# A change to a kernel

A Trainium2 kernel in raw Bass. Each change is traced through the code before it is run; then its result is given, and at the end why.

## The inputs

From the reference program:

~~~python
kernel_name = 'mk_metaformer_d1_conv_nchw768_r4_ed4381'
~~~

The reference program's inputs, by name, type and shape:

~~~text
x: float32 [8, 192, 16, 16]
L0_conv_Wq: float32 [192, 192]
L0_conv_Wk: float32 [192, 192]
L0_conv_Wv: float32 [192, 192]
L0_conv_Wo_w: float32 [192, 192]
L0_conv_Wo_b: float32 [192]
L0_conv_rel_pos_bias: float32 [12, 225]
L0_conv_rel_coords: int32 [64, 64]
L0_ffn_gate_w: float32 [192, 6]
L0_ffn_gate_b: float32 [6]
L0_ffn_w1: float32 [6, 192, 768]
L0_ffn_b1: float32 [6, 768]
L0_ffn_w2: float32 [6, 768, 192]
L0_ffn_b2: float32 [6, 192]
~~~

## The kernel

This version passes the check below. Parts that the changes do not touch are left out, as marked.

~~~python
import concourse.bass as bass
from concourse import mybir
from contextlib import ExitStack
import numpy as np
B, C, IMG = 8, 192, 16
WIN = 8
L = WIN * WIN
NH, HD = 12, 16
P = 128
N = B * IMG * IMG
NT = N // P
CH = C // 2
PAIRS = CH // (2 * HD)
E, F = 6, 768
FT = F // P
NREL = (2 * WIN - 1) ** 2
CAP = N + P
PADROW = E * CAP
NBLK = (2 * N + E * (P - 1)) // P
ROW = C + 2
SKIP = 1 << 20
REST = C - P
NCH = 2 * E
HW_F = F // 2
RC = 512
NSTEP = L * L // RC
NLOAD = 10
_at = {}
_n = 0
for _name, _w in (("ident", P), ("before", P), ("parity", 2), ("experts", 2 * E), ("region", E),
# ... lines 31 to 33 left out
NCONST = _n
def constants():
    c = np.zeros((P, NCONST), np.float32)
    p = np.arange(P)
    def put(name, v):
        a, b = _at[name]
        c[:, a:b] = v
# ... lines 41 to 43 left out
    put("experts", np.tile(np.arange(E), 2)[None, :])
# ... lines 45 to 52 left out
def program(nc, x, wqT, wkT, wvT, woT, wo_b, relT, coords, gate_w, gate_b, w1, b1, w2, b2,
# ... lines 54 to 56 left out
    ALU, ACT, AX = mybir.AluOpType, mybir.ActivationFunctionType, mybir.AxisListType
    NEG = -3.0e38
    bias_d = nc.dram_tensor("bias_d", [NH, L * L], f32, kind="Internal").ap()
    routed = nc.dram_tensor("routed", [PADROW + P, ROW], f32, kind="Internal").ap()
    made = nc.dram_tensor("made", [2 * N, C], f32, kind="Internal").ap()
    with ExitStack() as ctx:
        def sb(name, shape, dt=f32):
            return ctx.enter_context(nc.sbuf_tensor(name, shape, dt))
        def sem(name):
            return ctx.enter_context(nc.semaphore(name))
        cst = sb("cst", [P, NCONST])
        places = sb("places", [P, 2 * NT + 1], i32)
        wq, wk, wv = (sb(n, [CH, 2, C]) for n in ("wq", "wk", "wv"))
        wo = sb("wo", [CH + 1, 2, C])
        gw = sb("gw", [CH + 1, 2, E])
        w1h, w1m, w1l = (sb(n, [P, E, F], f32r) for n in ("w1h", "w1m", "w1l"))
# ... lines 73 to 77 left out
        bias = sb("bias", [P, NH, L])
        ones = sb("ones", [P, P], bf16)
        earlier = sb("earlier", [P, P], bf16)
# ... lines 81 to 99 left out
        xin = sb("xin", [CH, 2, P])
        xpad = sb("xpad", [P, ROW])
        xn = xpad[:, 0:C]
        xnT = sb("xnT", [CH, 2, P])
        qT = sb("qT", [CH, 2, P])
        kbd = sb("kbd", [CH, 2, 2, 2, L])
        vbd = [sb(f"vbd{n}", [P, 2, NH // 2, 2, HD + 1]) for n in range(2)]
        prob = [sb(f"prob{n}", [P, NH, L]) for n in range(2)]
        pT = sb("pT", [P, NH // 2, P])
        hid = pT[:, :, :].rearrange("p a b -> p (a b)")
        oT = sb("oT", [CH + 1, 2, P])
        rmax = sb("rmax", [P, NH])
        inv = sb("inv", [P, NH])
        osb = sb("osb", [P, C])
# ... lines 114 to 116 left out
        row = [[sb(f"row{n}{k}", [P, ROW]) for k in range(2)] for n in range(2)]
        rowin = [row[n][0] for n in range(2)]
        yrow = [row[n][1] for n in range(2)]
        xlT = sb("xlT", [CH + 1, 2, P])
# ... lines 121 to 125 left out
        cnt = [sb(f"cnt{n}", [P, E], bf16) for n in range(2)]
        seen = sb("seen", [P, E], bf16)
# ... lines 128 to 148 left out
        bank = [ctx.enter_context(nc.psum_tensor(f"bank{n}", [P, 512], f32)) for n in range(4)]
        up_ps = ctx.enter_context(nc.psum_tensor("up_ps", [P, 4, 512], f32))
        s_ps = up_ps[:, 0:3, 0:2 * P]
        bank7 = up_ps[:, 3, :]
        def banks_pT(t):
            a, b = (up_ps[:, 0, :], up_ps[:, 1, :]) if t.last() else (bank7, bank[3])
            return a[:, 0:3 * P], b[:, 0:3 * P]
        def bank_o(t):
            return up_ps[:, 2, :] if t.last() else bank[1]
        ident = cst[:, slice(*_at["ident"])]
        before = cst[:, slice(*_at["before"])]
# ... lines 160 to 163 left out
        twice = cst[:, slice(*_at["twice"])]
        s_const, s_bload = sem("s_const"), sem("s_bload")
        s_crd = [sem("s_crd0"), sem("s_crd1")]
        s_xin = sem("s_xin")
# ... lines 168 to 170 left out
        s_hot, s_bmm, s_bev, s_bias = (sem(n) for n in ("s_hot", "s_bmm", "s_bev", "s_bias"))
        s_bout = [sem("s_bout0"), sem("s_bout1")]
        s_hi, s_lo = sem("s_hi"), sem("s_lo")
        (p_x, p_xn, p_qk, p_v, p_s, p_pT, p_o, p_oT, p_y, p_xl, p_gate, p_pos) = (
            sem(n) for n in ("p_x", "p_xn", "p_qk", "p_v", "p_s", "p_pT", "p_o", "p_oT", "p_y", "p_xl", "p_gate", "p_pos"))
        a_qk, a_exp, a_pT, a_xn, a_xl, a_row, a_o, a_v = (
            sem(n) for n in ("a_qk", "a_exp", "a_pT", "a_xn", "a_xl", "a_row", "a_o", "a_v"))
        v_max, v_sub, v_x, v_mv, v_xn, v_inv, v_o = (
            sem(n) for n in ("v_max", "v_sub", "v_x", "v_mv", "v_xn", "v_inv", "v_o"))
        v_sc, v_top, v_topi, v_topf, v_pick, v_cnt = (
            sem(n) for n in ("v_sc", "v_top", "v_topi", "v_topf", "v_pick", "v_cnt"))
        v_y, v_st2, v_mv2, v_xl, v_pos, v_sp, v_sf, v_slot, v_seen = (
            sem(n) for n in ("v_y", "v_st2", "v_mv2", "v_xl", "v_pos", "v_sp", "v_sf", "v_slot", "v_seen"))
# ... lines 184 to 195 left out
        FIRST, LAST = -2, NT + 2
        LOOP_A, LOOP_B = 2, NT // 2 - 1
        class Tile:
            def __init__(self, i, d):
                self.n, self.par, self.fixed = 2 * i + d, d % 2, isinstance(i, int)
                self.pair = i + d // 2
            def there(self, ahead=0):
                return not self.fixed or 0 <= self.n + ahead < NT
            def last(self):
                return self.fixed and self.n == NT - 1
            def after(self, k):
                return not self.fixed or self.n >= k
        def wait_apart(eng, semaphore, value):
            eng.wait_ge(semaphore, value)
            eng.sem_inc(s_apart, 1)
        def windows(ap):
            return ap.rearrange("p (i w j) -> p w i j", i=WIN, w=2)
        def windowed(ap):
            return ap.rearrange("p (w i j) -> p w i j", w=2, i=WIN)
        w2_v = w2.rearrange("e (k f p) n -> (e k) p f n", k=2, p=P)
# ... lines 216 to 219 left out
        def pad_rows(eng, first):
            eng.wait_ge(g_dst, 3)
            eng.wait_ge(v_tab, 2)
            for e in range(first, E, 2):
                at = eng.value_load(pad_i[0:1, e:e + 1], min_val=e * CAP, max_val=e * CAP + N)
                eng.dma_start(routed[bass.ds(at, P), :], xpad[:, :]).then_inc(s_pad, 16)
        @block.sync
        def _(sp):
            def load_x(t):
                if not t.there():
                    return
                if t.after(1):
                    sp.wait_ge(p_x, t.n)
                sp.dma_start(xin[:, :, :], x_v[bass.ds(t.pair, 1), :, :, t.par * P:(t.par + 1) * P]
                             .rearrange("b p k n -> (b p) k n")).then_inc(s_xin, 16)
# ... lines 235 to 247 left out
            def load_bias(half):
                for n in range(2):
                    sp.wait_ge(s_bout[n], 16 * (NSTEP // 4) * (half + 1))
                a, b = half * L // 2, (half + 1) * L // 2
                for w in range(2):
                    sp.dma_start(bias[w * L + a:w * L + b, :, :],
                                 bias_d.rearrange("h (l m) -> l h m", l=L)[a:b, :, :]).then_inc(s_bias, 16)
# ... lines 255 to 264 left out
            def slot_(i, r):
                load_x(Tile(i, r + 3))
                load_chunk(i, r)
# ... lines 268 to 288 left out
            def load_rows(b, par):
                if not isinstance(b, int) or b >= 2:
                    sp.wait_ge(v_ring, b - 1)
                at = sp.value_load(off_i[0:1, bass.ds(b, 1)], min_val=0, max_val=PADROW)
                sp.dma_start(rowin[par][:, :], routed[bass.ds(at, P), :]).then_inc(s_rowin[par], 16)
# ... lines 294 to 309 left out
        def _(pool):
            def rstd_of(t, ready, mv_, veps_, rstd_, g_v, g_r, eps):
                if not t.there():
                    return
                wait_apart(pool, ready, t.n + 1)
                pool.tensor_scalar(veps_[:, :], mv_[:, 1:2], eps, None, ALU.add).then_inc(g_v, 1)
                pool.wait_ge(g_v, t.n + 1)
                pool.tensor_tensor(rstd_[:, :], veps_[:, :], half_neg[:, :], ALU.pow).then_inc(g_r, 1)
            def slot_(i, r):
                rstd_of(Tile(i, r - 2), v_mv2, mv2, veps2, rstd2, g_ve2, g_rs2, 1e-5)
                rstd_of(Tile(i, r + 2), v_mv, mv, veps, rstd, g_ve, g_rs, 1e-6)
                c = 2 * i + r - 1
                if not isinstance(i, int) or 0 <= c < NCH:
                    pool.wait_ge(s_hi, c + 1)
                    n = (P, REST)[1 - r]
                    pool.tensor_tensor((w1l, w1e)[1 - r][0:n, bass.ds(i - 1 + r, 1), :].rearrange("p a f -> p (a f)"),
                                       raw1[1 - r][0:n, :],
                                       (w1h, w1m)[1 - r][0:n, bass.ds(i - 1 + r, 1), :].rearrange("p a f -> p (a f)")
                                       .bitcast(f32), ALU.subtract)
                    pool.tensor_tensor(w2s[:, bass.ds(c * (FT // 2), FT // 2), C:2 * C], raw2[1 - r][:, :, :],
                                       w2s[:, bass.ds(c * (FT // 2), FT // 2), 0:C].bitcast(f32),
                                       ALU.subtract).then_inc(s_lo, 1)
                t = Tile(i, r - 3)
                if t.there():
                    pool.wait_ge(a_row, t.n + 1)
                    wait_apart(pool, v_slot, t.n + 1)
                    for k in range(2):
                        pool.indirect_dma_start(
                            out=routed[:, :], out_offset=bass.IndirectOffsetOnAxis(ap=slot[t.par][:, k:k + 1], axis=0),
                            in_=row[t.par][k][:, :], in_offset=None).then_inc(s_scat[t.par], 16)
            pool.wait_ge(s_set, 1)
            for s in range(FIRST, 2 * LOOP_A):
# ... lines 342 to 346 left out
            for s in range(NCH, NT):
                slot_(s // 2, s % 2)
            pool.wait_ge(p_xn, NT)
            pool.memset(xpad[:, :], 0.0).then_inc(g_dst, 1)
            pool.wait_ge(g_dst, 1)
# ... lines 352 to 355 left out
            def store_rows(b, par):
                wait_apart(pool, v_yrow, b + 1)
                pool.indirect_dma_start(
                    out=made[:, :], out_offset=bass.IndirectOffsetOnAxis(ap=dest[par][:, :], axis=0),
                    in_=yrow[par][:, 0:C], in_offset=None, bounds_check=bound, oob_is_err=False).then_inc(s_made[par], 16)
            with pool.Fori(0, NBLK // 2) as i:
                store_rows(2 * i, 0)
# ... lines 363 to 366 left out
        def _(act):
            act.dma_start(cst[:, :], const_d).then_inc(s_const, 16)
            act.dma_start(relraw[:, 0, :], relT[0:P, :]).then_inc(s_const, 16)
            act.dma_start(relraw[0:NREL - P, 1, :], relT[P:NREL, :]).then_inc(s_const, 16)
            act.dma_start(places[:, :], place_d).then_inc(s_bload, 16)
            for w_sb, w_dr in ((wq, wqT), (wk, wkT), (wv, wvT), (wo, woT), (gw, gate_w)):
                act.dma_start(w_sb[0:CH, :, :], w_dr.rearrange("(k p) n -> p k n", p=CH)).then_inc(s_bload, 16)
            act.dma_start(wo[CH:CH + 1, 1, :], wo_b.unsqueeze(0)).then_inc(s_bload, 16)
            act.dma_start(gw[CH:CH + 1, 1, :], gate_b.unsqueeze(0)).then_inc(s_bload, 16)
            act.dma_start(b1raw, b1).then_inc(s_bload, 16)
            act.dma_start(b2raw, b2).then_inc(s_bload, 16)
            def bias_out(n):
                act.wait_ge(s_bmm, n + 1)
                if n >= 2:
                    act.wait_ge(s_bout[n % 2], 16 * (n // 2))
                act.activation(bT[n % 2], bank[2 + n % 2][0:NH, :], ACT.Copy).then_inc(s_bev, 1)
                act.wait_ge(s_bev, n + 1)
                act.dma_start(bias_d[:, n * RC:(n + 1) * RC], bT[n % 2]).then_inc(s_bout[n % 2], 16)
            for n in range(NSTEP // 2):
                bias_out(n)
            def slot_(i, r):
                t = Tile(i, r - 1)
                if t.there():
                    act.wait_ge(p_pT, t.n + 1)
                    if t.after(1):
                        act.wait_ge(p_o, t.n)
                    act.activation(pT[:, 0:3, :], banks_pT(t)[0].rearrange("p (a b) -> p a b", a=3), ACT.Copy)
                    act.activation(pT[:, 3:6, :], banks_pT(t)[1].rearrange("p (a b) -> p a b", a=3), ACT.Copy).then_inc(a_pT, 1)
                t = Tile(i, r - 2)
                if t.there():
                    act.wait_ge(p_xl, t.n + 1)
                    if t.after(1):
                        act.wait_ge(p_gate, t.n)
                    act.activation(xlT[0:CH, :, :], bank7[0:CH, 0:2 * P].rearrange("p (k n) -> p k n", k=2),
                                   ACT.Copy).then_inc(a_xl, 1)
                t = Tile(i, r)
                if t.there():
                    act.wait_ge(v_sub, t.n + 1)
                    p3 = prob[t.par][:, :, :]
                    act.activation(p3, p3, ACT.Exp).then_inc(a_exp, 1)
                t = Tile(i, r + 1)
                if t.there():
                    act.wait_ge(p_qk, t.n + 1)
                    if t.after(1):
                        act.wait_ge(p_s, t.n)
                    act.activation(qT[:, :, :], bank[2][0:CH, 0:2 * P].rearrange("p (k n) -> p k n", k=2),
                                   ACT.Copy, scale=float(HD) ** -0.5)
                    for h in range(2):
                        ins = act.activation(kbd[:, :, :, h, :],
                                             bank[2][0:CH, 2 * P:4 * P].rearrange("p (k w m) -> p k w m", k=2, w=2),
                                             ACT.Copy, scale=parity[0:CH, h:h + 1])
                    ins.then_inc(a_qk, 1)
                t = Tile(i, r - 1)
                if t.there():
                    act.wait_ge(p_oT, t.n + 1)
                    if t.after(1):
                        act.wait_ge(p_y, t.n)
                    for k in range(2):
                        ins = act.activation(windows(oT[0:CH, k, :]), windowed(bank_o(t)[0:CH, k * P:(k + 1) * P]), ACT.Copy)
                    ins.then_inc(a_o, 1)
                t = Tile(i, r + 2)
                if t.there():
                    act.wait_ge(p_xn, t.n + 1)
                    if t.after(1):
                        act.wait_ge(p_v, t.n)
                    for k in range(2):
                        ins = act.activation(windowed(xnT[:, k, :]), windows(bank[0][0:CH, k * P:(k + 1) * P]), ACT.Copy)
                    ins.then_inc(a_xn, 1)
                t = Tile(i, r - 2)
                if t.there():
                    if t.after(2):
                        act.wait_ge(s_scat[t.par], 32 * t.pair)
                    act.activation(row[t.par][1][:, 0:C], row[t.par][0][:, 0:C], ACT.Copy).then_inc(a_row, 1)
                t = Tile(i, r + 1)
                if t.there():
                    act.wait_ge(p_v, t.n + 1)
                    if t.after(2):
                        act.wait_ge(p_o, t.n - 1)
                    for h in range(2):
                        for w in range(2):
                            ins = act.activation(
                                vbd[t.par][h * L:(h + 1) * L, w, :, h, 0:HD],
                                bank[3][w * L:(w + 1) * L, 0:C].rearrange("p (j h d) -> p j h d", h=2, d=HD)[:, :, h, :], ACT.Copy)
                    ins.then_inc(a_v, 1)
                c = 2 * i + r
                if not isinstance(i, int) or 0 <= c < NCH:
                    act.wait_ge(s_raw[r], (32 + 16 * r) * (i + 1))
                    act.activation((w1h, w1m)[r][:, bass.ds(i, 1), :].rearrange("p a f -> p (a f)"), raw1[r][:, :], ACT.Copy)
                    act.activation(w2s[:, bass.ds(c * (FT // 2), FT // 2), 0:C], raw2[r][:, :, :],
                                   ACT.Copy).then_inc(s_hi, 1)
            slot_(-1, 0)
            for n in range(NSTEP // 2, NSTEP):
# ... lines 459 to 469 left out
            def gelu(b):
                act.wait_ge(p_up, b + 1)
                if not isinstance(b, int) or b >= 1:
                    act.wait_ge(p_hT, b)
                act.activation(hid.rearrange("p (n c) -> p n c", n=2), up_ps[:, 0:2, 0:HW_F], ACT.Gelu).then_inc(a_gelu, 1)
            def hi(b):
                act.wait_ge(p_hT, b + 1)
                if not isinstance(b, int) or b >= 1:
                    act.wait_ge(p_dn, b)
                for n in range(2):
                    act.activation(hTh[:, 3 * n:3 * n + 3, :], up_ps[:, 2 + n, 0:3 * P].rearrange("p (a b) -> p a b", a=3),
                                   ACT.Copy).then_inc(a_hi, 1)
            def ylow_(b):
                act.wait_ge(p_dn, b + 1)
                if not isinstance(b, int) or b >= 1:
                    act.wait_ge(v_yrow, b)
                act.activation(ylow[:, :], bank[1][:, C:2 * C], ACT.Copy).then_inc(a_ylow, 1)
            gelu(0)
            hi(0)
# ... lines 489 to 496 left out
            for b in range(B):
                act.wait_ge(p_z, 2 * b + 2)
                act.activation(oc[b], bank[2 + b % 2][0:CH, :].rearrange("p (k n) -> p k n", k=2),
                               ACT.Copy).then_inc(a_z, 1)
        @block.vector
        def _(dve):
# ... lines 503 to 526 left out
            def one_hots(n):
                dve.wait_ge(s_crd[n % 2], 16 * (n // 2 + 1))
                if n >= 2:
                    dve.wait_ge(s_bmm, n - 1)
                for k in range(2):
                    ins = dve.tensor_scalar(hot[n % 2][:, k, :], crd[n % 2], relrow[:, k:k + 1], None, ALU.is_equal)
                ins.then_inc(s_hot, 1)
# ... lines 534 to 673 left out
            def then(ins):
                step[0] += 1
                ins.then_inc(v_tab, 1)
                dve.wait_ge(v_tab, step[0])
# ... lines 678 to 708 left out
            def x_parts(b, par):
                dve.wait_ge(p_bx, b + 1)
                if not isinstance(b, int) or b >= 1:
                    dve.wait_ge(p_up, b)
                first, rest = bank[0][:, 0:P], bank[0][0:REST, P:2 * P]
                dve.tensor_copy(xh, first)
                dve.tensor_copy(xe[0:REST, :], rest)
                dve.tensor_copy(xm[0:REST, :], rest).then_inc(v_bxh, 1)
                dve.tensor_copy(ring[:, bass.ds(b, 1)], rowin[par][:, C:C + 1].bitcast(i32)).then_inc(v_ring, 1)
                dve.wait_ge(v_bxh, b + 1)
                dve.tensor_tensor(xl, first, xh.bitcast(f32), ALU.subtract)
                dve.tensor_tensor(xm[REST:P, :], rest, xm[0:REST, :].bitcast(f32), ALU.subtract).then_inc(v_bx, 1)
            def lo(b):
                for n in range(2):
                    dve.wait_ge(a_hi, 2 * b + n + 1)
                    dve.tensor_tensor(hTl[:, 3 * n:3 * n + 3, :], up_ps[:, 2 + n, 0:3 * P].rearrange("p (a b) -> p a b", a=3),
                                      hTh[:, 3 * n:3 * n + 3, :].bitcast(f32), ALU.subtract).then_inc(v_lo, 1)
            def y_out(b, par, turn):
                dve.wait_ge(a_ylow, b + 1)
                if not isinstance(b, int) or b >= 2:
                    dve.wait_ge(s_made[par], 16 * turn)
                dve.wait_ge(v_ring, b + 1)
                dve.tensor_copy(dest[par][:, :], ring[:, bass.ds(b, 1)])
                dve.tensor_tensor(yrow[par][:, 0:C], bank[1][:, 0:C], ylow[:, :], ALU.add).then_inc(v_yrow, 1)
            x_parts(0, 0)
            x_parts(1, 1)
            def blk(b, par, turn):
                lo(b)
                if not isinstance(b, int) or b + 2 < NBLK:
                    x_parts(b + 2, par)
                y_out(b, par, turn)
# ... lines 740 to 746 left out
            def gated(t, k):
                if k == 0:
                    if t % 2 == 0:
                        dve.wait_ge(s_back[t // 2], 16)
                    if t >= 4:
                        dve.wait_ge(p_z, t - 3)
                else:
                    dve.wait_ge(v_z1, t + 1)
                dve.scalar_tensor_tensor(out=z[t % 4], in0=back[:, t, k * C:(k + 1) * C], scalar=gates[:, k, t:t + 1],
                                         in1=z[t % 4] if k else ytok[:, t, :], op0=ALU.mult,
                                         op1=ALU.add).then_inc(v_z if k else v_z1, 1)
            dve.wait_ge(v_gate, 3)
            for t in range(0, NT, 2):
# ... lines 760 to 763 left out
        def _(pe):
            def mm(o, a, b_, start=True, stop=True):
                return pe.matmul(o, a, b_, start=start, stop=stop)
            def gather(n):
                pe.wait_ge(s_hot, n + 1)
                if n >= 2:
                    pe.wait_ge(s_bev, n - 1)
                for k, rows in ((0, P), (1, NREL - P)):
                    for part in (relh, rell):
                        ins = mm(bank[2 + n % 2][0:NH, :], part[0:rows, k, :], hot[n % 2][0:rows, k, :],
                                 start=(k == 0 and part is relh), stop=(k == 1 and part is rell))
                ins.then_inc(s_bmm, 1)
            def position(t, part):
                if not t.there():
                    return
                if t.fixed and t.n == 0:
                    pe.wait_ge(s_bias, 64)
                if t.after(1):
                    pe.wait_ge(v_sub, t.n)
                for j in part:
                    mm(s_ps[:, j, :], ident,
                       bias[:, :, :].rearrange("p (k j h) m -> p k j (h m)", k=2, j=PAIRS)[:, :, j, :])
            def exponentials(t):
                if not t.there():
                    return
                pe.wait_ge(a_exp, t.n + 1)
                if t.last():
                    pe.wait_ge(v_sub, NT)
                if t.after(1) and not t.last():
                    pe.wait_ge(a_pT, t.n)
                if t.after(2) and not t.last():
                    pe.wait_ge(v_pos, t.n - 1)
                if t.there(1):
                    pe.wait_ge(a_v, t.n + 2)
                for j in range(NH // 2):
                    o = banks_pT(t)[j // 3][:, (j % 3) * P:(j % 3 + 1) * P]
                    ins = pe.transpose(o, prob[t.par][:, 2 * j:2 * j + 2, :], ident)
                ins.then_inc(p_pT, 1)
            def slot_(i, r):
                t = Tile(i, r)
                if t.there():
                    pe.wait_ge(a_qk, t.n + 1)
                    for half in range(2):
                        for w in range(2):
                            for j in range(PAIRS):
                                ins = pe.matmul(s_ps[w * L:(w + 1) * L, j, half * P:(half + 1) * P],
                                                qT[32 * j:32 * j + 32, half, w * L:(w + 1) * L],
                                                kbd[32 * j:32 * j + 32, half, w, :, :], start=False, stop=True,
                                                skip_group_check=True)
                    ins.then_inc(p_s, 1)
                t = Tile(i, r + 2)
                if t.there():
                    pe.wait_ge(s_xin, 16 * (t.n + 1))
                    if t.after(1):
                        pe.wait_ge(a_xn, t.n)
                    for k in range(2):
                        ins = pe.transpose(bank[0][:, k * CH:(k + 1) * CH], xin[:, k, :], ident[0:CH, 0:CH])
                    ins.then_inc(p_x, 1)
                if not Tile(i, r - 1).last():
                    exponentials(Tile(i, r - 1))
                t = Tile(i, r + 1)
                if t.there():
                    pe.wait_ge(a_xn, t.n + 1)
                    if t.after(1):
                        pe.wait_ge(a_qk, t.n)
                    for n, w_sb in enumerate((wq, wk)):
                        for half in range(2):
                            for k in range(2):
                                ins = mm(bank[2][0:CH, (2 * n + half) * P:(2 * n + half + 1) * P],
                                         w_sb[:, k, half * CH:(half + 1) * CH], xnT[:, k, :], start=k == 0, stop=k == 1)
                    ins.then_inc(p_qk, 1)
                t = Tile(i, r - 1)
                if t.there():
                    pe.wait_ge(a_pT, t.n + 1)
                    pe.wait_ge(a_v, t.n + 1)
                    if t.after(1) and not t.last():
                        pe.wait_ge(v_y, t.n)
                    for j in range(NH // 2):
                        for w in range(2):
                            ins = mm(bank_o(t)[w * L:(w + 1) * L, j * 2 * (HD + 1):(j + 1) * 2 * (HD + 1)],
                                     pT[:, j, w * L:(w + 1) * L], vbd[t.par][:, w, j, :, :])
                    ins.then_inc(p_o, 1)
                t = Tile(i, r - 2)
                if t.there():
                    pe.wait_ge(v_xl, t.n + 1)
                    if t.there(1):
                        pe.wait_ge(a_pT, t.n + 2)
                    else:
                        pe.wait_ge(v_pos, t.n)
                    for k in range(2):
                        ins = pe.transpose(bank7[0:CH, k * P:(k + 1) * P], row[t.par][0][:, k * CH:(k + 1) * CH], ident)
                    ins.then_inc(p_xl, 1)
                t = Tile(i, r + 1)
                if t.there():
                    if t.after(2):
                        pe.wait_ge(a_pT, t.n - 1)
                    elif t.n == 1:
                        pe.wait_ge(a_v, 1)
                    for k in range(2):
                        ins = mm(bank[3][:, 0:C], xnT[:, k, :], wv[:, k, :], start=k == 0, stop=k == 1)
                    ins.then_inc(p_v, 1)
                position(Tile(i, r + 1), range(1))
                t = Tile(i, r - 1)
                if t.there():
                    pe.wait_ge(v_o, t.n + 1)
                    for k in range(2):
                        ins = pe.transpose(bank_o(t)[0:CH, k * P:(k + 1) * P], osb[:, k * CH:(k + 1) * CH], ident)
                    ins.then_inc(p_oT, 1)
                t = Tile(i, r + 2)
                if t.there():
                    pe.wait_ge(v_xn, t.n + 1)
                    pe.wait_ge(v_x, t.n + 1)
                    for k in range(2):
                        ins = pe.transpose(bank[0][0:CH, k * P:(k + 1) * P], xn[:, k * CH:(k + 1) * CH], ident)
                    ins.then_inc(p_xn, 1)
                t = Tile(i, r - 2)
                if t.there():
                    pe.wait_ge(a_xl, t.n + 1)
                    for k in range(2):
                        ins = mm(bank7[:, 0:E], xlT[0:CH + k, k, :], gw[0:CH + k, k, :], start=k == 0, stop=k == 1)
                    ins.then_inc(p_gate, 1)
                position(Tile(i, r + 1), range(1, PAIRS))
                if Tile(i, r).last():
                    exponentials(Tile(i, r))
                t = Tile(i, r - 1)
                if t.there():
                    pe.wait_ge(a_o, t.n + 1)
                    for k in range(2):
                        ins = mm(bank_o(t)[:, 0:C], oT[0:CH + k, k, :], wo[0:CH + k, k, :], start=k == 0, stop=k == 1)
                    ins.then_inc(p_y, 1)
                t = Tile(i, r - 2)
                if t.there():
                    pe.wait_ge(v_cnt, t.n + 1)
                    if t.after(1):
                        pe.wait_ge(v_seen, t.n)
                    mm(bank7[:, 0:E], earlier[:, :], cnt[t.par][:, :], stop=False)
                    mm(bank7[:, 0:E], ones[:, :], seen[:, :], start=False).then_inc(p_pos, 1)
            pe.wait_ge(s_rel, 2)
            pe.wait_ge(s_set, 2)
            for n in range(NSTEP // 2):
# ... lines 904 to 907 left out
            pe.wait_ge(s_bev, NSTEP)
            pe.wait_ge(s_bload, 16 * NLOAD)
            slot_(-1, 1)
            for s in range(0, 2 * LOOP_A):
# ... lines 912 to 915 left out
            for s in range(2 * LOOP_B, LAST):
                slot_(s // 2, s % 2)
            pe.wait_ge(v_seen, NT)
            mm(bank[0][:, 0:E], ones[:, :], seen[:, :]).then_inc(p_tot, 1)
            def expert(b):
                return pe.value_load(exp_i[0:1, bass.ds(b, 1)], min_val=0, max_val=E - 1)
            def rows_in(b, par, done):
                pe.wait_ge(s_rowin[par], done)
                if not isinstance(b, int) or b >= 1:
                    pe.wait_ge(v_bx, b)
                pe.transpose(bank[0][:, 0:P], rowin[par][:, 0:P], ident)
                ins = pe.transpose(bank[0][0:REST, P:2 * P], rowin[par][:, P:C], ident)
                ins.then_inc(p_bx, 1)
            def up(b, e):
                pe.wait_ge(v_bx, b + 1)
                if not isinstance(b, int) or b >= 1:
                    pe.wait_ge(a_gelu, b)
                products = [(xh, w1h, P), (xl, w1h, P), (xh, w1l, P), (xm, w1m, P), (xe, w1e, REST + 2)]
                for n in range(2):
                    for k, (part, w_sb, rows) in enumerate(products):
                        w_e = w_sb[0:rows, :, :].rearrange("p a f -> p (a f)")[:, bass.ds(e * F + n * HW_F, HW_F)]
                        ins = mm(up_ps[:, n, 0:HW_F], part[0:rows, :], w_e, start=k == 0, stop=k == len(products) - 1)
                ins.then_inc(p_up, 1)
            def hidT(b):
                pe.wait_ge(a_gelu, b + 1)
                if not isinstance(b, int) or b >= 1:
                    pe.wait_ge(v_lo, 2 * b)
                for f in range(FT):
                    ins = pe.transpose(up_ps[:, 2 + f // 3, (f % 3) * P:(f % 3 + 1) * P], hid[:, f * P:(f + 1) * P], ident)
                ins.then_inc(p_hT, 1)
            def down(b, e):
                if not isinstance(b, int) or b >= 1:
                    pe.wait_ge(v_yrow, b)
                at2 = e * (FT * 2 * C)
                w2f = w2s[:, :, :].rearrange("p a c -> p (a c)")
                for f in range(FT):
                    if f % 3 == 0:
                        pe.wait_ge(v_lo, 2 * b + f // 3 + 1)
                    mm(bank[1][:, 0:2 * C], hTh[:, f, :], w2f[:, bass.ds(at2 + f * 2 * C, 2 * C)], start=f == 0, stop=False)
                    mm(bank[1][:, 0:C], hTl[:, f, :], w2f[:, bass.ds(at2 + f * 2 * C, C)], start=False, stop=False)
                mm(bank[1][:, 0:C], ones2[:, :], b2r[:, bass.ds(e * C, C)], start=False, stop=True).then_inc(p_dn, 1)
            pe.wait_ge(v_tab, 12)
            pe.wait_ge(s_lo, NCH)
# ... lines 959 to 963 left out
            def blk(b, par, nxt, done):
                hidT(b)
                if nxt >= 1:
                    up(b + 1, expert(b + 1))
                if nxt >= 2:
                    rows_in(b + 2, par, done)
                down(b, expert(b))
# ... lines 971 to 985 left out
_OUT = ((B, C, IMG, IMG), "float32")
def kernel(x, L0_conv_Wq, L0_conv_Wk, L0_conv_Wv, L0_conv_Wo_w, L0_conv_Wo_b, L0_conv_rel_pos_bias,
# ... lines 988 to 999 left out
    args = [nc.dram_tensor(n, a.shape, mybir.dt.from_np(a.dtype), kind="ExternalInput").ap() for n, a in arrays.items()]
    args.append(nc.dram_tensor("out_0", _OUT[0], mybir.dt.from_np(np.dtype(_OUT[1])), kind="ExternalOutput").ap())
# ... lines 1002 to 1005 left out
~~~

## The check

Each version is built for the chip and then run in the instruction-level simulator with its race detector on. The run must end, and the outputs must be finite and agree with the reference within bounds. A version can fail by a data race, a semaphore race, a deadlock, NaN or inf, wrong values, a read of memory that it has not written, or a refusal by the build. The simulator fills memory that was never written with NaN and refuses most reads of bytes that still belong to an earlier tile.

## Change 1, to the kernel above

~~~diff
--- before.py
+++ after.py
@@ -24,7 +24,7 @@
 HW_F = F // 2
 RC = 512
 NSTEP = L * L // RC
-NLOAD = 10
+NLOAD = 13
 _at = {}
 _n = 0
 for _name, _w in (("ident", P), ("before", P), ("parity", 2), ("experts", 2 * E), ("region", E),
@@ -66,7 +66,7 @@
             return ctx.enter_context(nc.semaphore(name))
         cst = sb("cst", [P, NCONST])
         places = sb("places", [P, 2 * NT + 1], i32)
-        wq, wk, wv = (sb(n, [CH, 2, C]) for n in ("wq", "wk", "wv"))
+        wq, wk, wv = (sb(n, [P, 2, C]) for n in ("wq", "wk", "wv"))
         wo = sb("wo", [CH + 1, 2, C])
         gw = sb("gw", [CH + 1, 2, E])
         w1h, w1m, w1l = (sb(n, [P, E, F], f32r) for n in ("w1h", "w1m", "w1l"))
@@ -100,7 +100,7 @@
         xin = sb("xin", [CH, 2, P])
         xpad = sb("xpad", [P, ROW])
         xn = xpad[:, 0:C]
-        xnT = sb("xnT", [CH, 2, P])
+        xnT = sb("xnT", [P, 2, P])
         qT = sb("qT", [CH, 2, P])
         kbd = sb("kbd", [CH, 2, 2, 2, L])
         vbd = [sb(f"vbd{n}", [P, 2, NH // 2, 2, HD + 1]) for n in range(2)]
@@ -149,9 +149,10 @@
         bank = [ctx.enter_context(nc.psum_tensor(f"bank{n}", [P, 512], f32)) for n in range(4)]
         up_ps = ctx.enter_context(nc.psum_tensor("up_ps", [P, 4, 512], f32))
         s_ps = up_ps[:, 0:3, 0:2 * P]
+        v_ps = bank[3][:, 2 * P:2 * P + C]
         bank7 = up_ps[:, 3, :]
         def banks_pT(t):
-            a, b = (up_ps[:, 0, :], up_ps[:, 1, :]) if t.last() else (bank7, bank[3])
+            a, b = (up_ps[:, 0, :], up_ps[:, 1, :]) if t.last() else (bank7, bank[1])
             return a[:, 0:3 * P], b[:, 0:3 * P]
         def bank_o(t):
             return up_ps[:, 2, :] if t.last() else bank[1]
@@ -171,8 +172,8 @@
         s_hot, s_bmm, s_bev, s_bias = (sem(n) for n in ("s_hot", "s_bmm", "s_bev", "s_bias"))
         s_bout = [sem("s_bout0"), sem("s_bout1")]
         s_hi, s_lo = sem("s_hi"), sem("s_lo")
-        (p_x, p_xn, p_qk, p_v, p_s, p_pT, p_o, p_oT, p_y, p_xl, p_gate, p_pos) = (
-            sem(n) for n in ("p_x", "p_xn", "p_qk", "p_v", "p_s", "p_pT", "p_o", "p_oT", "p_y", "p_xl", "p_gate", "p_pos"))
+        (p_x, p_xn, p_qkv, p_s, p_pT, p_o, p_oT, p_y, p_xl, p_gate, p_pos) = (
+            sem(n) for n in ("p_x", "p_xn", "p_qkv", "p_s", "p_pT", "p_o", "p_oT", "p_y", "p_xl", "p_gate", "p_pos"))
         a_qk, a_exp, a_pT, a_xn, a_xl, a_row, a_o, a_v = (
             sem(n) for n in ("a_qk", "a_exp", "a_pT", "a_xn", "a_xl", "a_row", "a_o", "a_v"))
         v_max, v_sub, v_x, v_mv, v_xn, v_inv, v_o = (
@@ -369,7 +370,10 @@
             act.dma_start(relraw[:, 0, :], relT[0:P, :]).then_inc(s_const, 16)
             act.dma_start(relraw[0:NREL - P, 1, :], relT[P:NREL, :]).then_inc(s_const, 16)
             act.dma_start(places[:, :], place_d).then_inc(s_bload, 16)
-            for w_sb, w_dr in ((wq, wqT), (wk, wkT), (wv, wvT), (wo, woT), (gw, gate_w)):
+            for w_sb, w_dr, half in ((wq, wqT, 0), (wk, wkT, 1), (wv, wvT, 0)):
+                act.dma_start(w_sb[:, 0, :], w_dr[0:P, :]).then_inc(s_bload, 16)
+                act.dma_start(w_sb[half * REST:(half + 1) * REST, 1, :], w_dr[P:C, :]).then_inc(s_bload, 16)
+            for w_sb, w_dr in ((wo, woT), (gw, gate_w)):
                 act.dma_start(w_sb[0:CH, :, :], w_dr.rearrange("(k p) n -> p k n", p=CH)).then_inc(s_bload, 16)
             act.dma_start(wo[CH:CH + 1, 1, :], wo_b.unsqueeze(0)).then_inc(s_bload, 16)
             act.dma_start(gw[CH:CH + 1, 1, :], gate_b.unsqueeze(0)).then_inc(s_bload, 16)
@@ -406,14 +410,14 @@
                     act.activation(p3, p3, ACT.Exp).then_inc(a_exp, 1)
                 t = Tile(i, r + 1)
                 if t.there():
-                    act.wait_ge(p_qk, t.n + 1)
+                    act.wait_ge(p_qkv, t.n + 1)
                     if t.after(1):
                         act.wait_ge(p_s, t.n)
                     act.activation(qT[:, :, :], bank[2][0:CH, 0:2 * P].rearrange("p (k n) -> p k n", k=2),
                                    ACT.Copy, scale=float(HD) ** -0.5)
                     for h in range(2):
                         ins = act.activation(kbd[:, :, :, h, :],
-                                             bank[2][0:CH, 2 * P:4 * P].rearrange("p (k w m) -> p k w m", k=2, w=2),
+                                             bank[3][0:CH, 0:2 * P].rearrange("p (k w m) -> p k w m", k=2, w=2),
                                              ACT.Copy, scale=parity[0:CH, h:h + 1])
                     ins.then_inc(a_qk, 1)
                 t = Tile(i, r - 1)
@@ -428,9 +432,11 @@
                 if t.there():
                     act.wait_ge(p_xn, t.n + 1)
                     if t.after(1):
-                        act.wait_ge(p_v, t.n)
-                    for k in range(2):
-                        ins = act.activation(windowed(xnT[:, k, :]), windows(bank[0][0:CH, k * P:(k + 1) * P]), ACT.Copy)
+                        act.wait_ge(p_qkv, t.n)
+                    act.activation(windowed(xnT[:, 0, :]), windows(bank[0][:, 0:P]), ACT.Copy)
+                    for h in range(2):
+                        ins = act.activation(windowed(xnT[h * REST:(h + 1) * REST, 1, :]), windows(bank[0][0:REST, P:2 * P]),
+                                             ACT.Copy)
                     ins.then_inc(a_xn, 1)
                 t = Tile(i, r - 2)
                 if t.there():
@@ -439,14 +445,14 @@
                     act.activation(row[t.par][1][:, 0:C], row[t.par][0][:, 0:C], ACT.Copy).then_inc(a_row, 1)
                 t = Tile(i, r + 1)
                 if t.there():
-                    act.wait_ge(p_v, t.n + 1)
+                    act.wait_ge(p_qkv, t.n + 1)
                     if t.after(2):
                         act.wait_ge(p_o, t.n - 1)
                     for h in range(2):
                         for w in range(2):
                             ins = act.activation(
                                 vbd[t.par][h * L:(h + 1) * L, w, :, h, 0:HD],
-                                bank[3][w * L:(w + 1) * L, 0:C].rearrange("p (j h d) -> p j h d", h=2, d=HD)[:, :, h, :], ACT.Copy)
+                                v_ps[w * L:(w + 1) * L, :].rearrange("p (j h d) -> p j h d", h=2, d=HD)[:, :, h, :], ACT.Copy)
                     ins.then_inc(a_v, 1)
                 c = 2 * i + r
                 if not isinstance(i, int) or 0 <= c < NCH:
@@ -781,8 +787,9 @@
                 if t.after(1):
                     pe.wait_ge(v_sub, t.n)
                 for j in part:
-                    mm(s_ps[:, j, :], ident,
-                       bias[:, :, :].rearrange("p (k j h) m -> p k j (h m)", k=2, j=PAIRS)[:, :, j, :])
+                    half = slice(j % 2 * L, (j % 2 + 1) * L)
+                    mm(s_ps[:, j, :], twice[half, :],
+                       bias[:, :, :].rearrange("p (k j h) m -> p k j (h m)", k=2, j=PAIRS)[half, :, j, :])
             def exponentials(t):
                 if not t.there():
                     return
@@ -793,111 +800,125 @@
                     pe.wait_ge(a_pT, t.n)
                 if t.after(2) and not t.last():
                     pe.wait_ge(v_pos, t.n - 1)
-                if t.there(1):
-                    pe.wait_ge(a_v, t.n + 2)
+                if t.after(1) and not t.last():
+                    pe.wait_ge(v_y, t.n)
                 for j in range(NH // 2):
                     o = banks_pT(t)[j // 3][:, (j % 3) * P:(j % 3 + 1) * P]
                     ins = pe.transpose(o, prob[t.par][:, 2 * j:2 * j + 2, :], ident)
                 ins.then_inc(p_pT, 1)
+            def scores(t):
+                if not t.there():
+                    return
+                pe.wait_ge(a_qk, t.n + 1)
+                for half in range(2):
+                    for w in range(2):
+                        for j in range(PAIRS):
+                            ins = pe.matmul(s_ps[w * L:(w + 1) * L, j, half * P:(half + 1) * P],
+                                            qT[32 * j:32 * j + 32, half, w * L:(w + 1) * L],
+                                            kbd[32 * j:32 * j + 32, half, w, :, :], start=False, stop=True,
+                                            skip_group_check=True)
+                ins.then_inc(p_s, 1)
+            def x_turn(t):
+                if not t.there():
+                    return
+                pe.wait_ge(s_xin, 16 * (t.n + 1))
+                if t.after(1):
+                    pe.wait_ge(a_xn, t.n)
+                for k in range(2):
+                    ins = pe.transpose(bank[0][:, k * CH:(k + 1) * CH], xin[:, k, :], ident[0:CH, 0:CH])
+                ins.then_inc(p_x, 1)
+            def project(t):
+                if not t.there():
+                    return
+                pe.wait_ge(a_xn, t.n + 1)
+                if t.after(1):
+                    pe.wait_ge(a_qk, t.n)
+                    pe.wait_ge(a_v, t.n)
+                lo, hi = slice(0, REST), slice(REST, P)
+                for half in range(2):
+                    of = slice(half * CH, (half + 1) * CH)
+                    q_at, k_at = (bank[n][0:CH, half * P:(half + 1) * P] for n in (2, 3))
+                    mm(q_at, wq[:, 0, of], xnT[:, 0, :], stop=False)
+                    mm(k_at, wk[:, 0, of], xnT[:, 0, :], stop=False)
+                    mm(q_at, wq[lo, 1, of], xnT[lo, 1, :], start=False)
+                    mm(k_at, wk[hi, 1, of], xnT[hi, 1, :], start=False)
+                mm(v_ps, xnT[:, 0, :], wv[:, 0, :], stop=False)
+                mm(v_ps, xnT[lo, 1, :], wv[lo, 1, :], start=False).then_inc(p_qkv, 1)
+            def weigh(t):
+                if not t.there():
+                    return
+                pe.wait_ge(a_pT, t.n + 1)
+                pe.wait_ge(a_v, t.n + 1)
+                if t.after(1) and not t.last():
+                    pe.wait_ge(v_y, t.n)
+                for j in range(NH // 2):
+                    for w in range(2):
+                        ins = mm(bank_o(t)[w * L:(w + 1) * L, j * 2 * (HD + 1):(j + 1) * 2 * (HD + 1)],
+                                 pT[:, j, w * L:(w + 1) * L], vbd[t.par][:, w, j, :, :])
+                ins.then_inc(p_o, 1)
+            def xl_turn(t):
+                if not t.there():
+                    return
+                pe.wait_ge(v_xl, t.n + 1)
+                if t.there(1):
+                    pe.wait_ge(a_pT, t.n + 2)
+                else:
+                    pe.wait_ge(v_pos, t.n)
+                for k in range(2):
+                    ins = pe.transpose(bank7[0:CH, k * P:(k + 1) * P], row[t.par][0][:, k * CH:(k + 1) * CH], ident)
+                ins.then_inc(p_xl, 1)
+            def o_turn(t):
+                if not t.there():
+                    return
+                pe.wait_ge(v_o, t.n + 1)
+                for k in range(2):
+                    ins = pe.transpose(bank_o(t)[0:CH, k * P:(k + 1) * P], osb[:, k * CH:(k + 1) * CH], ident)
+                ins.then_inc(p_oT, 1)
+            def xn_turn(t):
+                if not t.there():
+                    return
+                pe.wait_ge(v_xn, t.n + 1)
+                pe.wait_ge(v_x, t.n + 1)
+                pe.transpose(bank[0][:, 0:P], xn[:, 0:P], ident)
+                pe.transpose(bank[0][0:REST, P:2 * P], xn[:, P:C], ident).then_inc(p_xn, 1)
+            def gate(t):
+                if not t.there():
+                    return
+                pe.wait_ge(a_xl, t.n + 1)
+                for k in range(2):
+                    ins = mm(bank7[:, 0:E], xlT[0:CH + k, k, :], gw[0:CH + k, k, :], start=k == 0, stop=k == 1)
+                ins.then_inc(p_gate, 1)
+            def y_of(t):
+                if not t.there():
+                    return
+                pe.wait_ge(a_o, t.n + 1)
+                for k in range(2):
+                    ins = mm(bank_o(t)[:, 0:C], oT[0:CH + k, k, :], wo[0:CH + k, k, :], start=k == 0, stop=k == 1)
+                ins.then_inc(p_y, 1)
+            def count(t):
+                if not t.there():
+                    return
+                pe.wait_ge(v_cnt, t.n + 1)
+                if t.after(1):
+                    pe.wait_ge(v_seen, t.n)
+                mm(bank7[:, 0:E], earlier[:, :], cnt[t.par][:, :], stop=False)
+                mm(bank7[:, 0:E], ones[:, :], seen[:, :], start=False).then_inc(p_pos, 1)
             def slot_(i, r):
-                t = Tile(i, r)
-                if t.there():
-                    pe.wait_ge(a_qk, t.n + 1)
-                    for half in range(2):
-                        for w in range(2):
-                            for j in range(PAIRS):
-                                ins = pe.matmul(s_ps[w * L:(w + 1) * L, j, half * P:(half + 1) * P],
-                                                qT[32 * j:32 * j + 32, half, w * L:(w + 1) * L],
-                                                kbd[32 * j:32 * j + 32, half, w, :, :], start=False, stop=True,
-                                                skip_group_check=True)
-                    ins.then_inc(p_s, 1)
-                t = Tile(i, r + 2)
-                if t.there():
-                    pe.wait_ge(s_xin, 16 * (t.n + 1))
-                    if t.after(1):
-                        pe.wait_ge(a_xn, t.n)
-                    for k in range(2):
-                        ins = pe.transpose(bank[0][:, k * CH:(k + 1) * CH], xin[:, k, :], ident[0:CH, 0:CH])
-                    ins.then_inc(p_x, 1)
+                scores(Tile(i, r))
+                x_turn(Tile(i, r + 2))
                 if not Tile(i, r - 1).last():
                     exponentials(Tile(i, r - 1))
-                t = Tile(i, r + 1)
-                if t.there():
-                    pe.wait_ge(a_xn, t.n + 1)
-                    if t.after(1):
-                        pe.wait_ge(a_qk, t.n)
-                    for n, w_sb in enumerate((wq, wk)):
-                        for half in range(2):
-                            for k in range(2):
-                                ins = mm(bank[2][0:CH, (2 * n + half) * P:(2 * n + half + 1) * P],
-                                         w_sb[:, k, half * CH:(half + 1) * CH], xnT[:, k, :], start=k == 0, stop=k == 1)
-                    ins.then_inc(p_qk, 1)
-                t = Tile(i, r - 1)
-                if t.there():
-                    pe.wait_ge(a_pT, t.n + 1)
-                    pe.wait_ge(a_v, t.n + 1)
-                    if t.after(1) and not t.last():
-                        pe.wait_ge(v_y, t.n)
-                    for j in range(NH // 2):
-                        for w in range(2):
-                            ins = mm(bank_o(t)[w * L:(w + 1) * L, j * 2 * (HD + 1):(j + 1) * 2 * (HD + 1)],
-                                     pT[:, j, w * L:(w + 1) * L], vbd[t.par][:, w, j, :, :])
-                    ins.then_inc(p_o, 1)
-                t = Tile(i, r - 2)
-                if t.there():
-                    pe.wait_ge(v_xl, t.n + 1)
-                    if t.there(1):
-                        pe.wait_ge(a_pT, t.n + 2)
-                    else:
-                        pe.wait_ge(v_pos, t.n)
-                    for k in range(2):
-                        ins = pe.transpose(bank7[0:CH, k * P:(k + 1) * P], row[t.par][0][:, k * CH:(k + 1) * CH], ident)
-                    ins.then_inc(p_xl, 1)
-                t = Tile(i, r + 1)
-                if t.there():
-                    if t.after(2):
-                        pe.wait_ge(a_pT, t.n - 1)
-                    elif t.n == 1:
-                        pe.wait_ge(a_v, 1)
-                    for k in range(2):
-                        ins = mm(bank[3][:, 0:C], xnT[:, k, :], wv[:, k, :], start=k == 0, stop=k == 1)
-                    ins.then_inc(p_v, 1)
-                position(Tile(i, r + 1), range(1))
-                t = Tile(i, r - 1)
-                if t.there():
-                    pe.wait_ge(v_o, t.n + 1)
-                    for k in range(2):
-                        ins = pe.transpose(bank_o(t)[0:CH, k * P:(k + 1) * P], osb[:, k * CH:(k + 1) * CH], ident)
-                    ins.then_inc(p_oT, 1)
-                t = Tile(i, r + 2)
-                if t.there():
-                    pe.wait_ge(v_xn, t.n + 1)
-                    pe.wait_ge(v_x, t.n + 1)
-                    for k in range(2):
-                        ins = pe.transpose(bank[0][0:CH, k * P:(k + 1) * P], xn[:, k * CH:(k + 1) * CH], ident)
-                    ins.then_inc(p_xn, 1)
-                t = Tile(i, r - 2)
-                if t.there():
-                    pe.wait_ge(a_xl, t.n + 1)
-                    for k in range(2):
-                        ins = mm(bank7[:, 0:E], xlT[0:CH + k, k, :], gw[0:CH + k, k, :], start=k == 0, stop=k == 1)
-                    ins.then_inc(p_gate, 1)
-                position(Tile(i, r + 1), range(1, PAIRS))
+                project(Tile(i, r + 1))
+                weigh(Tile(i, r - 1))
+                xl_turn(Tile(i, r - 2))
+                position(Tile(i, r + 1), range(PAIRS))
+                o_turn(Tile(i, r - 1))
+                xn_turn(Tile(i, r + 2))
+                gate(Tile(i, r - 2))
                 if Tile(i, r).last():
                     exponentials(Tile(i, r))
-                t = Tile(i, r - 1)
-                if t.there():
-                    pe.wait_ge(a_o, t.n + 1)
-                    for k in range(2):
-                        ins = mm(bank_o(t)[:, 0:C], oT[0:CH + k, k, :], wo[0:CH + k, k, :], start=k == 0, stop=k == 1)
-                    ins.then_inc(p_y, 1)
-                t = Tile(i, r - 2)
-                if t.there():
-                    pe.wait_ge(v_cnt, t.n + 1)
-                    if t.after(1):
-                        pe.wait_ge(v_seen, t.n)
-                    mm(bank7[:, 0:E], earlier[:, :], cnt[t.par][:, :], stop=False)
-                    mm(bank7[:, 0:E], ones[:, :], seen[:, :], start=False).then_inc(p_pos, 1)
+                y_of(Tile(i, r - 1))
+                count(Tile(i, r - 2))
             pe.wait_ge(s_rel, 2)
             pe.wait_ge(s_set, 2)
             for n in range(NSTEP // 2):
~~~

### Trace

1. The hunks, in order.
- `NLOAD` 10 to 13: PE waits for `s_bload` >= 208.
- `wq, wk, wv` become [128, 2, 192]; `xnT` becomes [128, 2, 128].
- `v_ps = bank[3][:, 256:448]` is new; the second `banks_pT` bank moves from `bank[3]` to `bank[1]`.
- `p_qk` and `p_v` merge into `p_qkv`.
- Weight loads: two DMAs each for wq, wk, wv, split 128 + 64 rows.
- ACT: K is read from `bank[3][0:96, 0:256]`; `xnT` is written by three copies; V is read from `v_ps`; three waits move to `p_qkv`.
- `position` uses `twice[half]` and `bias[half]`, 64 rows, and is called once with j = 0, 1, 2.
- `exponentials` drops the wait `a_v >= t.n + 2` and gains `v_y >= t.n`.
- The PE slot is split into functions; `project` and `xn_turn` are new in content.

2. Count of `s_bload`. Before: places 1, weights 5, two biases, b1raw, b2raw, total 10, equal to the old constant. After: 1 + 6 + 2 + 2 + 2 = 13, and 16 * 13 = 208 is the full count. The wait stands before `slot_(-1, 1)`, which holds `project(Tile 0)`.

3. Written bytes of the weights and `xnT`. REST = 64. `wq[0:64, 1]` and `wv[0:64, 1]` are loaded with half 0, `wk[64:128, 1]` with half 1. `project` reads `wq[lo, 1]`, `wk[hi, 1]`, `wv[lo, 1]`, exactly those. `xn_turn` writes channels 0:128 to `bank[0][:, 0:128]` and channels 128:192 to `bank[0][0:64, 128:256]`. ACT copies the second part to both `xnT[0:64, 1]` and `xnT[64:128, 1]`, so `xnT[hi, 1]` pairs with `wk[hi, 1]`. Both operands of that matmul start at partition 64, as the Trainium skill, TensorE: Matmul & The Clock Gate, requires for the row tile position. Bytes per partition do not grow.

4. Accumulation groups in `project`. Q lives in bank 2, K in bank 3. For half 0: Q start, K start, Q add, K add. The two open groups sit in different banks, so neither start clears the other's bits. Half 1 starts after half 0 has closed. The V start then clears the bits of bank 3 after K is finished. By the Trainium skill, PSUM — Partial Sum Buffer, a start clears bits and leaves data, so K at columns 0:256 stays readable. The sums cover 192 channels each.

5. Row tiles inside bank 3. The K add on rows 64:128 and the V add on rows 0:64 are different row tiles writing one bank. Could they overlap? Between them stands `mm(v_ps, xnT[:, 0, :], wv[:, 0, :], stop=False)`, which takes all 128 rows of the array. The adjacent lo/hi pair, Q add and K add, goes to banks 2 and 3. No two disjoint row tiles are neighbours in one bank.

6. Bank 3 and bank 2 against ACT. `p_qkv` rises once per tile on the last V matmul; matmuls complete in program order. For tile 0 ACT waits `p_qkv >= 1`; tile 7 waits 8; tile 15 waits 16. `project(t)` for t >= 1 waits `a_qk >= t.n` and `a_v >= t.n`, so the ACT reads of tile t-1 are complete. In ACT's slot s-1 both counts for tile s rise, and PE needs them in slot s, so no cycle forms. For tile 0, bank 3 was last used by the bias gather, closed by `pe.wait_ge(s_bev, NSTEP)`. The overwrite of `xnT` for tile t waits `p_qkv >= t.n`, after all reads of tile t-1.

7. The dropped wait `a_v >= t.n + 2` guarded bank 3 against the transposes. These no longer write bank 3, so nothing is left for it to guard. The dropped `a_pT >= t.n - 1` before the V matmul goes for the same reason.

8. Bank 1 now carries four uses per tile: transposed probabilities, the weighted output, the `o_turn` transposes, and y. Slot s handles tile t = s-1 for all four.
- `exponentials(t)` waits `v_y >= t.n`, taken by its old use in `weigh` as DVE's read of y for tile t-1. Tile 1 waits 1, tile 8 waits 8, tile 14 waits 14. `y_of(t-1)` was issued in slot s-1. The DVE slot is left out, so its order is not traced. Moving this wait ahead of `project(s+1)` hangs only if DVE's y step for tile s-2 stands behind something needing `p_pT` of tile s-1 or `p_qkv` of tile s+1. The printed users of those counts are on ACT only.
- ACT's read of `bank[1][:, 0:384]` waits `p_pT`; `weigh(t)` waits `a_pT >= t.n + 1`, which rises on the second copy, the one reading bank 1.
- ACT's `oT` read of tile t-1 is closed by `y_of` waiting `a_o`.
- Tile 0 has no earlier bank 1 user in the printed lines. Tile 15 uses `up_ps` banks 0 to 2.

9. `position`. Slices are 0:64, 64:128, 0:64 for j = 0, 1, 2, written to `up_ps` banks 0, 1, 2, so adjacent row tiles have different banks. `load_bias` fills both `bias[0:64]` and `bias[64:128]` with the same rows l, in four DMAs, and tile 0 waits `s_bias >= 64`. The result is right when `twice[p, m]` is 1 for p mod 64 = m mod 64 over 128 columns. The line of `constants` that fills `twice`, and its width, are left out, so this is not settled by the printed lines. The name already exists in the passing version. Dtypes are fp32 on both sides.

10. The start flag of `position` and the later `scores`. Each j matmul has 128 output partitions and 256 columns with start set, so bits are set over all four quadrants on columns 0:256. `scores` adds with `start=False` there. Between them no PE write touches those banks, except for tile 15, whose `exponentials` follows `scores(15)` and waits `v_sub >= NT`. Each call waits `v_sub >= t.n`; j = 1, 2 now issue earlier in the slot but behind that same wait, which j = 0 already had at this place.

11. `scores` is unchanged in content. It adds onto bias written by 64-row matmuls a slot earlier, with full-row matmuls such as `o_turn` and `xn_turn` between. Bank 0 keeps `v_x` and `a_xn` waits; `xn_turn` raises `p_xn` on its last transpose.

12. Weighing. No printed line yields a race, an unwritten read or a cycle. The riskiest new access is the transpose into `bank[1]` in `exponentials`, closed by `pe.wait_ge(v_y, t.n)` before it and `pe.wait_ge(a_pT, t.n + 1)` after it. The open points are the contents of `twice`, which would give wrong values or a refusal on shape, and the unprinted DVE order. The forecast is a pass.

Verdict before the run: it passes the check (chance of passing: 77 in 100).

### Result

The version failed with a data race.

~~~text
PsumBankConflict: PSUM bank conflict (core 0): PE WRITE(bank3) and the earlier PE WRITE(bank3) both use PSUM bank 3, partitions 0-31, and nothing orders them: the earlier instruction is PE instruction #46 and engine PE is only synchronized with PE instructions through #36. PSUM collision: two Tensor Engine matmuls from different row tiles (stationary operands at SBUF partitions 64 and 0, tiling mode 64x128) write the same PSUM bank quadrant (partitions 0-95 and 0-127) without ordering. The PE array runs different row tiles of one tiling mode concurrently; on trn2 this is NRT error 1004 (PSUM_COLLISION) at 4 or more fp32 columns per matmul and silently wrong sums at 1-2 columns.
Prior Instruction I-2403 :  PE Matmult out=[dt.float32@bank3_set+128:[[512, 96], [1, 128]]] in=[dt.float32@xnT_set+16512:[[256, 64], [1, 128]], dt.float32@wk_set+24864:[[384, 64], [1, 96]]] start_tensor_calc=False stop_tensor_calc=True tile_size=(64, 128) tile_position=(64, 0) 
Current Instruction I-2405 :  PE Matmult out=[dt.float32@bank3_set+256:[[512, 128], [1, 192]]] in=[dt.float32@wv_set+192:[[384, 64], [1, 192]], dt.float32@xnT_set+128:[[256, 64], [1, 128]]] start_tensor_calc=False stop_tensor_calc=True tile_size=(64, 128) tile_position=(0, 0)  update:S[p_qkv]++1
~~~

## Trying a fix

The earlier instruction, I-2403, is the second half's `mm(k_at, wk[hi, 1, of], ...)`: tile position (64, 0), columns 128:256 of bank 3. The current one, I-2405, is the V add on `wv[lo, 1, :]`: position (0, 0), columns 256:448. Both use mode 64x128 and share quadrants. Step 5 relied on the 128-row V start between them, but no wait on completion orders the pair; PE is synchronized only through #36. The change set this off by putting V beside K in bank 3 while keeping V's remainder on `lo`. A wait, an explicit drain or one 64-row tile per bank would repair it. `xnT[hi, 1, :]` already holds the same 64 channels, so loading V's remainder at `hi` needs no semaphore. Q alone uses `lo`, in bank 2; `position` gives each bank one fixed 64-row tile.

~~~diff
--- before.py
+++ after.py
@@ -371,5 +371,5 @@
             act.dma_start(relraw[0:NREL - P, 1, :], relT[P:NREL, :]).then_inc(s_const, 16)
             act.dma_start(places[:, :], place_d).then_inc(s_bload, 16)
-            for w_sb, w_dr, half in ((wq, wqT, 0), (wk, wkT, 1), (wv, wvT, 0)):
+            for w_sb, w_dr, half in ((wq, wqT, 0), (wk, wkT, 1), (wv, wvT, 1)):
                 act.dma_start(w_sb[:, 0, :], w_dr[0:P, :]).then_inc(s_bload, 16)
                 act.dma_start(w_sb[half * REST:(half + 1) * REST, 1, :], w_dr[P:C, :]).then_inc(s_bload, 16)
@@ -844,5 +844,5 @@
                     mm(k_at, wk[hi, 1, of], xnT[hi, 1, :], start=False)
                 mm(v_ps, xnT[:, 0, :], wv[:, 0, :], stop=False)
-                mm(v_ps, xnT[lo, 1, :], wv[lo, 1, :], start=False).then_inc(p_qkv, 1)
+                mm(v_ps, xnT[hi, 1, :], wv[hi, 1, :], start=False).then_inc(p_qkv, 1)
             def weigh(t):
                 if not t.there():
~~~

Every 64-row add into bank 3 now sits at row 64, and every one into bank 2 at row 0, so the reported pair is gone. The load fills exactly `wv[64:128, 1, :]`, both V operands start at partition 64, and the DMA count stays 13. Still untested are the left-out contents of `twice`, the left-out DVE order, and the change from 64-row `position` to 32-row `scores` in `up_ps`. These leave a moderate risk of a second fault. Chance of passing: 80 in 100.

The patched version passed the check.

The run confirms that moving V's remainder to `hi` removes the reported conflict and that no second fault shows in the simulator; the patched version was not run on a chip. The patch cures the fault: K's and V's remainder adds share a row tile and run in the array's order. It gives up no part of the change. Neither hunk was tested alone, and the printed lines show no other place to mend.

## Why change 1 failed

The deciding rule is in the message and in the Trainium skill, PSUM — Partial Sum Buffer: different row tiles of one tiling mode must not write one bank and quadrant together, and software must synchronise them. Disjoint columns do not help. Before the change, the Q, K and V operands all started at partition 0, with 96 rows each, and K and V sat in different banks.

On a chip an actual overlap raises error 1004 at 4 or more fp32 columns per matmul, as here; at 1-2 columns the sums are silently wrong.

The trace in hindsight. Step 5 asked about the exact pair and closed it wrongly: "Between them stands `mm(v_ps, xnT[:, 0, :], wv[:, 0, :], stop=False)`, which takes all 128 rows of the array". It took an intervening full-row matmul to order the two writes, and cited no rule for it. Step 12 is therefore wrong in "No printed line yields a race", and it ranked the guarded `bank[1]` transpose above this unguarded pair.

Step 11 leans on the same assumption with "full-row matmuls ... between". Those lines stand in the patched version. From tile 2 on, the `a_o` wait in `y_of` already orders them, because `o_turn` raises `p_oT` after `position`. For tiles 0 and 1 the reason is likely that the 32-row and 64-row matmuls are different tiling modes. The counts in steps 2, 3 and 6 hold.

To carry over. When a change makes matmuls use different row tiles, as 64-row operands at partitions 0 and 64 do here, list for each PSUM bank the row tiles that write it, and for each two of them look for a semaphore wait in between that needs the earlier matmul to be complete, or an explicit drain. Without such a wait or drain, two different row tiles of one tiling mode in one bank and quadrant count as unordered, even with disjoint columns and a full-row matmul between them.
